# A change to a kernel

A Trainium2 kernel in raw Bass. Each change is traced through the code before it is run; then its result is given, and at the end why.

## The inputs

From the reference program:

~~~python
kernel_name = 'mk_gnn_resnorm_d4_gnn_r8_a44f54'
~~~

The reference program's inputs, by name, type and shape:

~~~text
x: float32 [6250, 128]
src: int32 [206250]
dst: int32 [206250]
edge_attr_64: float32 [206250, 64]
L0_gnn_W1: float32 [320, 128]
L0_gnn_b1: float32 [128]
L0_gnn_W2: float32 [128, 128]
L0_gnn_b2: float32 [128]
L0_gnn_U1: float32 [256, 128]
L0_gnn_c1: float32 [128]
L0_gnn_U2: float32 [128, 128]
L0_gnn_c2: float32 [128]
L0_gnn_gamma: float32 [128]
L0_gnn_beta: float32 [128]
L1_gnn_W: float32 [128, 128]
L1_gnn_att_src: float32 [4, 32]
L1_gnn_att_dst: float32 [4, 32]
L1_gnn_gat_bias: float32 [128]
L1_gnn_skip_W: float32 [128, 128]
L1_gnn_skip_b: float32 [128]
L1_gnn_ln_g: float32 [128]
L1_gnn_ln_b: float32 [128]
L2_gnn_W_src: float32 [128, 128]
L2_gnn_b_src: float32 [128]
L2_gnn_W_dst: float32 [128, 128]
L2_gnn_b_dst: float32 [128]
L2_gnn_W_val: float32 [128, 128]
L2_gnn_b_val: float32 [128]
L2_gnn_attn_l: float32 [4, 32]
L2_gnn_attn_r: float32 [4, 32]
L3_gnn_W: float32 [128, 128]
L3_gnn_att_src: float32 [8, 16]
L3_gnn_att_dst: float32 [8, 16]
L3_gnn_bias: float32 [128]
L3_gnn_gamma: float32 [128]
L3_gnn_beta: float32 [128]
~~~

## The kernel

This version passes the check below. Parts that the changes do not touch are left out, as marked.

~~~python
import concourse.bass as bass
from concourse import mybir
from contextlib import ExitStack
def gnn_program(nc, A, out):
    fp32 = mybir.dt.float32
    i32 = mybir.dt.int32
    ALU = mybir.AluOpType
    ACT = mybir.ActivationFunctionType
    AX = mybir.AxisListType
    P = 128
    N = out.shape[0]
    ED = A["edge_attr_64"].shape[0]
    K = A["src"].shape[2]
    CH = A["src"].shape[0]
    TILES = K * CH
    PAIRS = CH // 2
    GR = -(-K // 2)
    NP = A["x_cols"].shape[1]
    Q = 4
    BLK = Q * P
    NS = NP // BLK
    H, F = 8, 16
    FW = F + 1
    MW = H * FW
    SW = MW + H
    RW = SW + H
    JH = H * K
    S1 = K + 1
    NB = N // 64 + 1
    NBLK = -(-N // P)
    QN = [min(Q, NBLK - Q * s) for s in range(NS)]
    BATCH = [(0, 4), (4, 8), (8, 12), (12, K)]
    HALF = 8
    PARTED = [(0, 6), (6, 11), (11, K)]
    BIG = float(2 ** 100)
    SLOPE = 0.2
    EPS_LN = 1e-5
    PIECES = 4
    PIECE = TILES // PIECES
    JOIN = 2 * H * S1 + 2 * JH
    ctx = ExitStack()
    with ctx:
        def sb(name, shape, dt=fp32):
            return ctx.enter_context(nc.sbuf_tensor(name, shape, dt))
        counters = []
        def sem(name, counter=False):
            s = ctx.enter_context(nc.semaphore(name))
            if counter:
                counters.append(s)
            return s
        def chunk_sem(name):
            return sem(name, counter=True)
        def dram(name, shape, dt=fp32):
            return nc.dram_tensor(name, shape, dt, kind="Internal").ap()
# ... lines 55 to 62 left out
        G = sb("G", [P, 2, K, SW])
# ... lines 64 to 66 left out
        rel = sb("rel", [P, TILES])
        jtab = sb("jtab", [1, CH * GR], i32)
        idx = sb("idx", [P, 2, K], i32)
        EF = HALF * P
# ... lines 71 to 74 left out
        def part(n):
            o = taken[0]
            taken[0] += n
            return shared[:, o:o + n]
        adt = part((NB + 2) * H).rearrange("p (j h) -> p j h", h=H)
        adz = part(GR * (JH + K - 1)).rearrange("p (g c) -> p g c", g=GR)
        marks = part(2 * 3 * P).rearrange("p (b n) -> p b n", b=2)
        join = part(2 * JOIN).rearrange("p (b n) -> p b n", b=2)
# ... lines 83 to 101 left out
        NH = NBLK * H
# ... lines 103 to 112 left out
        def ring(flat, at, count, width=BLK):
            return flat[:, at:at + count * width].rearrange("p (r n) -> p r n", r=count)
# ... lines 115 to 121 left out
        def rowsof(a):
            return a.rearrange("p (q f) -> p q f", f=P)
# ... lines 124 to 136 left out
        head8 = sb("head8", [P, H])
        head4 = sb("head4", [P, H])
        w1e = sb("w1e", [P, 2, P])
        w2u = sb("w2u", [P, P])
        u1 = sb("u1", [P, 2, P])
        u2 = sb("u2", [P, P])
        wsk = sb("wsk", [P, P])
        wext = sb("wext", [P, 3, RW])
        atts = sb("atts", [P, 6, H])
        reps = sb("reps", [P, 6, P])
        biasrep = sb("biasrep", [P, 3, RW])
        b2_u1 = sb("b2_u1", [1, P])
        COL = {n: k for k, n in enumerate(
            ["L0_gnn_c1", "L0_gnn_b2", "L3_gnn_bias", "L3_gnn_gamma", "L3_gnn_beta", "L1_gnn_att_src",
             "L1_gnn_att_dst", "L2_gnn_attn_l", "L2_gnn_attn_r", "L3_gnn_att_src", "L3_gnn_att_dst",
             "L2_gnn_b_src", "L2_gnn_b_dst"])}
        REP = ["L0_gnn_gamma", "L1_gnn_ln_g", "L0_gnn_c2", "L1_gnn_gat_bias", "L0_gnn_beta", "L1_gnn_ln_b"]
        cols = sb("cols", [P, len(COL)])
        def col(name):
            return cols[:, COL[name]:COL[name] + 1]
        acc_flat = acc[:, :, :].rearrange("p w n -> p (w n)")
        TE = K * P + 1
        t_int = acc_flat[0:CH, 0:TE].bitcast(i32)
        t_flt = acc_flat[0:CH, TE:2 * TE]
        t_marks = acc_flat[0:CH, 2 * TE:2 * TE + 3 * K * P].rearrange("p (m n) -> p m n", m=3)
        TO = 2 * TE + 3 * K * P
        t_dst = acc_flat[:, TO:TO + TILES].bitcast(i32)
        TJ = TO + TILES
        t_join = acc_flat[0:CH, TJ:TJ + JOIN]
        t_small = acc_flat[0:CH, TJ + JOIN:TJ + JOIN + 8 * S1].rearrange("p (m k) -> p m k", m=8)
        TW = TJ + JOIN + 8 * S1
        t_skip = acc_flat[:, TW:TW + P]
        SO = 4 * BLK
        wT = scratch[:, SO:SO + 4 * P].rearrange("p (a n) -> p a n", a=4)
        w2t = scratch[:, SO + 4 * P:SO + 5 * P]
        w1 = scratch[:, SO + 5 * P:SO + 7 * P].rearrange("p (a n) -> p a n", a=2)
        b1rep = scratch[:, SO + 7 * P:SO + 8 * P]
        t_bias = scratch[0:1, SO + 8 * P:SO + 8 * P + 3 * RW].rearrange("p (l n) -> p l n", l=3)
        assert SO + 8 * P + 3 * RW <= 2 * K * SW
        assert TW + P <= (NB + 2) * SW
        ps = ctx.enter_context(nc.psum_tensor("ps", [P, 8, BLK], fp32))
        ps_mT = [ps[:, 0, :], ps[:, 1, :]]
        ps_sum = [ps[:, 2 + g // 3, (g % 3) * SW:(g % 3 + 1) * SW] for g in range(GR)]
        ps_pre = [ps[:, 5, :], ps[:, 6, :]]
        ps_sc = [ps[:, 5, b * P:(b + 1) * P] for b in range(2)]
        ps_fac = ps[:, 6, 3 * P:3 * P + 2 * H]
        ps_run = ps[0:1, 6, 0:2 * H * S1]
        ps_col = ps[:, 6, 2 * P:2 * P + 2]
        ps_wgt = ps[:, 7, 0:JH]
        ps_max = ps[:, 7, P:P + JH]
        ps_iota = ps[:, 7, 3 * P:4 * P]
        n_aggT, n_hidden, n_update, n_turned = (ps[:, k, :] for k in range(4))
        n_tab = [ps[:, 4 + k, 0:2 * RW] for k in range(2)]
        n_some = ps[0:NBLK, 4, 0:P]
        n_weighed, n_y_rows, f_relu_rows = ps[:, 0:2, :], ps[:, 6:8, :], ps[:, 4:6, :]
        loaded = sem("inputs_loaded")
        first_loaded = sem("first_inputs_loaded")
        x_loaded = [sem(f"features_loaded{k}") for k in range(4)]
        row0_stored = [sem(f"first_rows_stored{k}") for k in range(4)]
        gather_paced = sem("gather_paced")
        built = sem("constants_built")
        cleared = sem("weights_cleared")
        targets_in = sem("targets_loaded")
        step = sem("vector_setup_step")
        setup_pe = sem("setup_products_ready")
        setup_copied = sem("setup_products_copied")
        tables_in = sem("edge_tables_stored")
        row0_out, row0_ready = sem("first_rows_multiplied"), sem("first_rows_ready")
        btab_out, btab_ready = sem("target_halves_multiplied"), sem("target_halves_ready")
        acc_clear = sem("accumulators_cleared")
        iota_kept = sem("counts_kept")
        adz_clear = sem("padded_scores_cleared")
        gathered = [[sem(f"rows_gathered{m}_{b}") for b in range(2)] for m in range(2)]
        idx_loaded = [sem(f"indices_loaded{b}") for b in range(2)]
        ef_loaded = [sem(f"edge_features_loaded{b}") for b in range(2)]
        marks_loaded = [sem(f"marks_loaded{b}") for b in range(2)]
        memb_ready = chunk_sem("membership_ready")
        turned = [chunk_sem(f"membership_turned{j}") for j in range(4)]
        turned_kept = [chunk_sem(f"membership_turned_kept{j}") for j in range(4)]
        spread_in = [sem(f"targets_spread{b}") for b in range(2)]
        spread_ready = chunk_sem("spread_membership_ready")
        messages = chunk_sem("messages_ready")
        summed = [chunk_sem(f"window_sums_of_part{p}_ready") for p in range(3)]
        added = [chunk_sem(f"window_sums_added{g}") for g in range(GR)]
        pre_ready = [chunk_sem(f"preactivation_ready{j}") for j in range(4)]
        pre_added = [chunk_sem(f"preactivation_added{j}") for j in range(4)]
        hidden = [chunk_sem(f"hidden_ready{j}") for j in range(4)]
        sc_kept = chunk_sem("source_scores_kept")
        sc_ready = chunk_sem("scores_ready")
        sc_copied = chunk_sem("scores_copied")
        adz_ready = chunk_sem("target_scores_padded")
        dst_done = chunk_sem("target_scores_added")
        seg_fwd, seg_all = chunk_sem("segment_maxima_forward"), chunk_sem("segment_maxima_ready")
# ... lines 230 to 258 left out
        CHUNK_ROWS = [slice(0, CH // 16 * 16), slice(CH // 16 * 16, CH)]
        N_LOADS = 16 + len(COL) + len(REP)
        N_BUILT = 11
        XP = [0, 1, 4, 8, NS]
        STEP_TABLES, STEP_ATT = 16, 17
        INNER, OUTER = 2 * NS, 3 * NS
        SLOTS = range(-3, NS + 4)
        PART = 4
        def at(t, late):
            return t - late if 0 <= t - late < NS else None
        def cols_of(s):
            return slice(s * BLK, s * BLK + QN[s] * P)
        def even(s, a, b):
            return acc[:, 8 * s + 1:8 * s + 2 * QN[s]:2, a:b]
        def odd_low(s, a, b):
            return acc[0:64, 8 * s:8 * s + 2 * QN[s] - 1:2, a:b]
        def odd_high(s, a, b):
            return acc[64:P, 8 * s + 2:8 * s + 2 * QN[s] + 1:2, a:b]
        PARTS = [(0, PART * Q), (PART * Q, NBLK)]
        def shares(m, s):
            return sel[:, m, s * Q * H:(s * Q + QN[s]) * H].rearrange("p (q h) -> p q h", h=H)
        def ring_uses(g, count):
            return g // count
        def past(l, c):
            return 2 + CH * l + c
        def gpast(l, c):
            return 2 + CH * (l - 1) + c
        @block.sync
        def _(sp):
            n_in = [0]
            def load(dst, src, s=loaded):
                sp.dma_start(dst, src).then_inc(s, 16)
                n_in[0] += s is loaded
# ... lines 292 to 298 left out
            def load_indices(l, c, b):
                sp.dma_start(idx[:, b, :], A["src"][bass.ds(c, 1), :, :]
                             .rearrange("o p k -> p (o k)")).then_inc(idx_loaded[b], 16)
            def load_edge_features(c, b):
                t0 = c * (K * P)
                sp.dma_start(ef[0:ED, b, :], A["edge_attr_64"][:, bass.ds(t0, EF)]).then_inc(ef_loaded[b], 16)
                sp.dma_start(ef[ED:2 * ED, b, 0:K * P - EF],
                             A["edge_attr_64"][:, bass.ds(t0 + EF, K * P - EF)]).then_inc(ef_loaded[b], 16)
# ... lines 307 to 310 left out
            def store_first(s):
                sp.wait_ge(row0_ready, s + 1)
                sp.dma_start(rows[0][s * BLK:(s + 1) * BLK, :].rearrange("(q p) c -> p q c", p=P),
                             rowsof(scratch[:, (s % 4) * BLK:(s % 4 + 1) * BLK])).then_inc(row0_stored[s % 4], 16)
# ... lines 315 to 347 left out
            def spread_targets(l, c, b):
                sp.dma_start(spread[b].rearrange("p k n -> p (k n)"),
                             rel_all[bass.ds(c, 1), :].to_broadcast([P, K * P])).then_inc(spread_in[b], 16)
            def load_marks(l, c, b):
                sp.dma_start(marks[0:JH, b, :], marks_all[bass.ds(c * K, K), :].unsqueeze(0)
                             .to_broadcast([H, K, 3 * P])).then_inc(marks_loaded[b], 16)
                sp.dma_start(join[0:1, b, :], joins_all[bass.ds(c, 1), :]).then_inc(marks_loaded[b], 16)
            def edges(l, c, b, h, last=False):
                if last:
                    return
                sp.wait_ge(gathered[l // 2][b], 16 * K * (PAIRS * (l % 2) + h + 1))
                load_indices(l, c + 2, b)
                if l == 0:
                    sp.wait_ge(pre_ready[3], past(0, c))
                    load_edge_features(c + 2, b)
                else:
                    sp.wait_ge(dst_done, gpast(l, c))
                    spread_targets(l, c + 2, b)
                    sp.wait_ge(max_ready, gpast(l, c))
                    sp.wait_ge(maxf_ready, gpast(l, c))
                    sp.wait_ge(carry_ready, gpast(l, c))
                    load_marks(l, c + 2, b)
# ... lines 370 to 384 left out
            def store_features(l, s):
                g = NS * l + s
                n, r = QN[s], g % 3
                sp.wait_ge(n_xnew, g + 1)
                sp.dma_start(xrows[l + 1][s * BLK:s * BLK + n * P, :].rearrange("(q p) c -> p q c", p=P),
                             rowsof(s_new[:, r, 0:n * P])).then_inc(xnew_stored[r], 16)
            def store_table(l, s):
                g = NS * l + s
                n, r = QN[s], g % 2
                sp.wait_ge(n_tab_in, g + 1)
                sp.dma_start(rows[l + 1][s * BLK:s * BLK + n * P, :].rearrange("(q p) c -> p q c", p=P),
                             tab[:, r, 0:n, 0:SW]).then_inc(stored[r], 16)
            def node_stage(l):
                sp.wait_ge(summed[2], past(l, CH - 1))
                if l == 0:
                    sp.wait_ge(tables_in, 16 * 10)
# ... lines 401 to 449 left out
        def _(pool):
# ... lines 451 to 477 left out
            def edges(l, c, b, h, early=False):
                pool.wait_ge(idx_loaded[b], 16 * (PAIRS * l + h + 1))
                if not early:
                    pool.wait_ge(messages, past(l, c - 2))
                pool.sem_inc(gather_paced, 1)
                for t in range(K):
                    nc.gpsimd.indirect_dma_start(
                        G[:, b, t, 0:rows[l].shape[1]], None, rows[l],
                        bass.IndirectOffsetOnAxis(idx[:, b, t:t + 1], 0)).then_inc(gathered[l // 2][b], 16)
# ... lines 487 to 533 left out
            for l in range(4):
                if l:
                    pool.wait_ge(summed[2], past(l - 1, CH - 1))
                    node_stage(l - 1)
                    for r in range(2):
# ... lines 539 to 559 left out
        def _(pe):
# ... lines 561 to 592 left out
            def turn(l, c, b, batches):
                if 0 in batches:
                    pe.wait_ge(memb_ready, past(l, c))
                for j in batches:
                    if j < 2:
                        pe.wait_ge(turned_kept[j + 2], past(l, c - 1))
                    else:
                        pe.wait_ge(turned_kept[j - 2], past(l, c))
                    for k in range(*BATCH[j]):
                        o = (k - BATCH[j][0]) * P
# ... lines 603 to 605 left out
            def sums(l, c, b, width, parts):
                if c is not None:
                    pe.wait_ge(added[GR - 1], past(l, c - 1))
                for k in range(K):
                    if l == 0 and k in (0, 4, 8, 12):
                        pe.wait_ge(hidden[k // 4], past(0, c))
                    last = mm(ps_sum[k // 2][:, 0:width], memb[:, b, k * P:(k + 1) * P],
                              msg[:, b, k, 0:width], start=k % 2 == 0, stop=k % 2 == 1 or k == K - 1)
                    for p in range(3):
                        if k + 1 == PARTED[p][1]:
                            last.then_inc(summed[p], 1)
            def window_numbers(c):
                return nc.values_load_multi_w_load_instructions(
                    jtab[0:1, bass.ds(c * GR, GR)], engines=(pe.engine,), min_val=0, max_val=NB - 1,
                    skip_runtime_bounds_check_because="targets are node numbers")[1]
            def pre(c, b, j, win):
                pe.wait_ge(turned_kept[j], past(0, c))
                if j < 2:
                    pe.wait_ge(pre_added[j + 2], past(0, c - 1))
                else:
                    pe.wait_ge(pre_added[j - 2], past(0, c))
                for k in range(*BATCH[j]):
                    o = ps_pre[j % 2][:, (k - BATCH[j][0]) * P:(k - BATCH[j][0] + 1) * P]
                    mm(o, membT[:, k, :], btab[:, bass.ds(win[k // 2], 1), :].rearrange("p o f -> p (o f)"),
                       start=True, stop=False)
                    h = k // HALF
                    last = mm(o, ef[:, b, (k - h * HALF) * P:(k - h * HALF + 1) * P], w1e[:, h, :], start=False, stop=True)
                last.then_inc(pre_ready[j], 1)
            def mlp(c, b, h, ahead=True):
                win = window_numbers(c)
                pe.wait_ge(ef_loaded[b], 32 * (h + 1))
                pre(c, b, 0, win)
                pre(c, b, 1, win)
                if ahead:
                    turn(0, c + 1, 1 - b, (0, 1))
                pre(c, b, 2, win)
                if ahead:
                    turn(0, c + 1, 1 - b, (2,))
                pre(c, b, 3, win)
                if ahead:
                    turn(0, c + 1, 1 - b, (3,))
                sums(0, c, b, P + 1, None)
            def target_scores(l, c, b, k0, k1):
                if k0 == 0:
                    pe.wait_ge(adz_ready, gpast(l, c))
                    pe.wait_ge(spread_ready, gpast(l, c))
                for k in range(k0, k1):
                    last = mm(ps_sc[b][0:JH, :], adz[:, k // 2, K - 1 - k:K - 1 - k + JH], spread[b][:, k, :],
                              start=k == 0, stop=False)
                if k1 == K:
                    last.then_inc(dst_done, 1)
            def attention(l, c, b, ahead=True):
                pe.wait_ge(sc_kept, gpast(l, c))
                mm(ps_sc[b][0:JH, :], sflat[:, :], ident[:, :], start=False, stop=True).then_inc(sc_ready, 1)
                pe.wait_ge(seg_all, gpast(l, c))
                for w, e, s in ((0, P - 1, 1), (1, 0, 0)):
                    last = mm(ps_run[:, w * H * S1:(w + 1) * H * S1].rearrange("p (h k) -> p h k", h=H)[:, :, s:s + K],
                              segm[0:JH, e:e + 1], ident[0:JH, 0:JH].rearrange("p (h k) -> p h k", h=H),
                              start=True, stop=True)
                last.then_inc(ends_out, 1)
                pe.wait_ge(run_kept, gpast(l, c))
                pe.wait_ge(carry_ready, gpast(l, c))
                for w in range(2):
                    last = mm(ps_col[0:JH, w:w + 1], carry[0:1, w * JH:(w + 1) * JH], ones[0:1, 0:1],
                              start=True, stop=True)
                last.then_inc(carry_out, 1)
                if ahead:
                    pe.wait_ge(sc_copied, gpast(l, c))
                    target_scores(l, c + 1, 1 - b, 0, 8)
                if l == 1:
                    pe.wait_ge(maxf_ready, gpast(l, c))
                    nc.tensor.transpose(ps_max, maxf[0:JH, :], ident[0:JH, 0:JH]).then_inc(maxf_turned, 1)
                pe.wait_ge(wgt_ready, gpast(l, c))
                nc.tensor.transpose(ps_wgt, wgt[0:JH, :], ident[0:JH, 0:JH]).then_inc(wgt_turned, 1)
                if ahead:
                    target_scores(l, c + 1, 1 - b, 8, K)
                pe.wait_ge(fac_less, gpast(l, c))
                mm(ps_fac, memb[0:1, b, 0:P], factor[0:1, 2 * H:4 * H], start=True, stop=True).then_inc(fac_out, 1)
                pe.wait_ge(messages, past(l, c))
                if l == 1:
                    pe.wait_ge(maxf_kept, gpast(l, c))
                sums(l, c, b, SW if l == 1 else MW, None)
            def edges(l, c, b, h, ahead=True):
                if l == 0:
                    mlp(c, b, h, ahead)
                else:
                    attention(l, c, b, ahead)
            def turn_means(s):
                pe.wait_ge(n_agg, s + 1)
                if s:
                    pe.wait_ge(n_aggT_in, s)
                for q in range(QN[s]):
                    last = nc.tensor.transpose(n_aggT[:, q * P:(q + 1) * P], acc[:, 2 * (Q * s + q) + 1, 0:P], ident[:, :])
                last.then_inc(n_aggT_out, 1)
            def hidden_products(s):
                d = cols_of(s)
                n = QN[s] * P
                if s:
                    pe.wait_ge(n_hid_in, s)
                mm(n_hidden[:, 0:n], u1[:, 0, :], xT[:, d], start=True, stop=False)
                pe.wait_ge(n_aggT_in, s + 1)
                mm(n_hidden[:, 0:n], w2u[:, :], s_agg[:, s % 2, 0:n], start=False, stop=False)
                if s == 0:
                    pe.wait_ge(n_some_row, 32)
                mm(n_hidden[:, 0:n], b2_u1[0:1, :], some_row[0:1, d], start=False, stop=True).then_inc(n_hid_out, 1)
            def update(l, s):
                g = NS * l + s
                if l == 0:
                    pe.wait_ge(n_hid_in, s + 1)
                if s:
                    pe.wait_ge(n_var[0], g)
                for q in range(QN[s]):
                    f = slice(q * P, (q + 1) * P)
                    if l == 0:
                        last = mm(n_update[:, f], s_hid[:, s % 2, f], u2[:, :], start=True, stop=True)
                    else:
                        mm(n_update[:, f], xT[:, s * BLK + q * P:s * BLK + (q + 1) * P], wsk[:, :],
                           start=True, stop=False)
                        last = mm(n_update[:, f], ones[0:1, :], reps[0:1, 3, :], start=False, stop=True)
                last.then_inc(n_upd, 1)
# ... lines 726 to 764 left out
            for l in range(4):
                if l:
                    pe.wait_ge(added[GR - 1], past(l - 1, CH - 1))
                    node_stage(l - 1)
                    pe.wait_ge(n_tab_in, NS * l)
# ... lines 770 to 772 left out
                if l:
                    target_scores(l, 0, 0, 0, K)
                else:
                    turn(0, 0, 0, (0, 1, 2, 3))
                edges(l, 0, 0, 0)
                with pe.Fori(0, PAIRS - 1) as i:
                    edges(l, 2 * i + 1, 1, i)
                    edges(l, 2 * i + 2, 0, i + 1)
                edges(l, CH - 1, 1, PAIRS - 1, ahead=False)
            for s in range(NS):
                pe.wait_ge(b_feat, s + 1)
# ... lines 784 to 798 left out
        def _(act):
            def copy(dst, src):
                return nc.scalar.activation(dst, src, ACT.Copy)
# ... lines 802 to 814 left out
            def keep_turned(l, c, j):
                act.wait_ge(turned[j], past(l, c))
                if l == 0:
                    act.wait_ge(pre_ready[j], past(l, c - 1))
                k0, k1 = BATCH[j]
                copy(membT[:, k0:k1, :], ps_mT[j % 2][:, 0:(k1 - k0) * P].rearrange("p (k n) -> p k n", k=k1 - k0)
                     ).then_inc(turned_kept[j], 1)
            def window_numbers(c):
                return nc.values_load_multi_w_load_instructions(
                    jtab[0:1, bass.ds(c * GR, GR)], engines=(act.engine,), min_val=0, max_val=NB - 1,
                    skip_runtime_bounds_check_because="targets are node numbers")[1]
            def pad_scores(l, c):
                win = window_numbers(c)
                act.wait_ge(dst_done, gpast(l, c - 1))
                for g in range(GR):
                    last = copy(adz[:, g, K - 1:K - 1 + JH].rearrange("p (h k) -> p h k", k=K)[:, :, 0],
                                adt[:, bass.ds(win[g] + 1, 1), :].rearrange("p o h -> p (o h)"))
                last.then_inc(adz_ready, 1)
            def relu(c, b, j):
                act.wait_ge(pre_added[j], past(0, c))
                m = msg[:, b, BATCH[j][0]:BATCH[j][1], 0:P]
                nc.scalar.activation(m, m, ACT.Relu).then_inc(hidden[j], 1)
            def mlp(c, b, ahead=True):
                for j in range(4):
                    relu(c, b, j)
                    if ahead and j == 1:
                        keep_turned(0, c + 1, 0)
                        keep_turned(0, c + 1, 1)
                    if ahead and j > 1:
                        keep_turned(0, c + 1, j)
            def attention(l, c, b, h, ahead=True):
                act.wait_ge(gathered[l // 2][b], 16 * K * (PAIRS * (l % 2) + h + 1))
                copy(sflat[:, :].rearrange("p (h k) -> p h k", h=H),
                     G[:, b, :, MW:SW].rearrange("p k h -> p h k")).then_inc(sc_kept, 1)
                if ahead:
                    pad_scores(l, c + 1)
                act.wait_ge(seg_fwd, gpast(l, c))
                copy(pair_sm[0:JH, 0:P], ps_sc[b][0:JH, :]).then_inc(sc_copied, 1)
                act.wait_ge(fac_diff, gpast(l, c))
                nc.scalar.activation(factor[0:1, 2 * H:3 * H], factor[0:1, 2 * H:3 * H], ACT.Exp).then_inc(fac_exp, 1)
                if l == 1:
                    act.wait_ge(maxf_turned, gpast(l, c))
                    copy(msg[:, b, :, MW:SW].rearrange("p k h -> p h k"),
                         ps_max.rearrange("p (h k) -> p h k", h=H)).then_inc(maxf_kept, 1)
                act.wait_ge(diff_ready, gpast(l, c))
                nc.scalar.activation(wgt[0:JH, :], diff[0:JH, :], ACT.Exp).then_inc(wgt_ready, 1)
            def edges(l, c, b, h, ahead=True):
                if l == 0:
                    mlp(c, b, ahead)
                else:
                    attention(l, c, b, h, ahead)
            def normalise(dst, src, k, r, n, signal):
                for q in range(n):
                    f = slice(q * P, (q + 1) * P)
                    last = nc.scalar.activation(dst[:, f], src[:, f], ACT.Identity, bias=shift[:, k, r, q:q + 1],
                                                scale=rstd[:, k, r, q:q + 1])
                last.then_inc(signal, 1)
            def keep_means(s):
                act.wait_ge(n_aggT_out, s + 1)
                if s >= 2:
                    act.wait_ge(n_hid_out, s - 1)
                n = QN[s] * P
                copy(s_agg[:, s % 2, 0:n], n_aggT[:, 0:n]).then_inc(n_aggT_in, 1)
            def keep_hidden(s):
                act.wait_ge(n_hid_out, s + 1)
                if s >= 2:
                    act.wait_ge(n_upd, s - 1)
                n = QN[s] * P
                nc.scalar.activation(s_hid[:, s % 2, 0:n], n_hidden[:, 0:n], ACT.Relu,
                                     bias=col("L0_gnn_c1")).then_inc(n_hid_in, 1)
            def inner(l, s):
                g = NS * l + s
                act.wait_ge(n_shift[0], g + 1)
                if s >= 2:
                    act.wait_ge(n_var[1], g - 1)
                normalise(n_y_rows[:, g % 2, :], s_r[:, g % 2, :], 0, g % 2, QN[s], n_y)
# ... lines 891 to 898 left out
            def keep_rows(l, s):
                g = NS * l + s
                act.wait_ge(n_newT, g + 1)
                copy(xT[:, cols_of(s)], n_turned[:, 0:QN[s] * P]).then_inc(n_kept, 1)
# ... lines 903 to 912 left out
            def own_weights(part):
                j0, j1 = PARTS[part]
                act.wait_ge(n_dm, part + 1)
                e = sel[:, :, j0 * H:j1 * H]
                nc.scalar.activation(e, e, ACT.Exp).then_inc(n_w, 1)
# ... lines 918 to 944 left out
            for l in range(4):
                if l:
                    act.wait_ge(added[GR - 1], past(l - 1, CH - 1))
                    node_stage(l - 1)
                    act.wait_ge(n_adt, NS * l)
# ... lines 950 to 956 left out
                with act.Fori(0, PAIRS - 1) as i:
                    edges(l, 2 * i + 1, 1, i)
                    edges(l, 2 * i + 2, 0, i + 1)
                edges(l, CH - 1, 1, PAIRS - 1, ahead=False)
            for s in range(NS):
                act.wait_ge(n_newT, OUTER + s + 1)
# ... lines 963 to 966 left out
            def batch_normalise(s):
                if s >= 2:
                    act.wait_ge(f_res, s - 1)
                n = QN[s] * P
                nc.scalar.activation(f_relu_rows[:, s % 2, 0:n], acc_flat[:, s * BLK:s * BLK + n], ACT.Relu, bias=bnsc[:, 1:2],
                                     scale=bnsc[:, 0:1]).then_inc(f_relu, 1)
            def last_rows(s):
                g = INNER + s
                act.wait_ge(n_shift[0], g + 1)
                if s >= 3:
                    act.wait_ge(xnew_stored[g % 3], 16 * ring_uses(g, 3))
                normalise(s_new[:, g % 3, :], ps[:, s % 2, :], 0, s % 2, QN[s], n_xnew)
# ... lines 979 to 986 left out
        def _(dve):
# ... lines 988 to 990 left out
            def link(ins):
                done[0] += 1
                ins.then_inc(step, 1)
                dve.wait_ge(step, done[0])
# ... lines 995 to 997 left out
            def first_rows(s):
                dve.wait_ge(row0_out, s + 1)
                if s >= 4:
                    dve.wait_ge(row0_stored[s % 4], 16 * (s // 4))
                tt(rowsof(scratch[:, (s % 4) * BLK:(s % 4 + 1) * BLK]), rowsof(ps[:, s % 2, :]),
                   b1rep.unsqueeze(1).to_broadcast([P, Q, P]), ALU.add).then_inc(row0_ready, 1)
# ... lines 1004 to 1010 left out
            link(nc.vector.tensor_copy(rel[:, :], t_dst))
            def make_membership(l, c, b):
                for p in range(3):
                    k0, k1 = PARTED[p]
                    n = k1 - k0
                    r = rel[:, bass.ds(c * K + k0, n)].unsqueeze(2).to_broadcast([P, n, P])
                    w = ps_iota.unsqueeze(1).to_broadcast([P, n, P])
                    dve.wait_ge(summed[p], past(l, c - 2))
                    last = tt(memb[:, b, k0 * P:k1 * P].rearrange("p (k n) -> p k n", k=n), r, w, ALU.is_equal)
                last.then_inc(memb_ready, 1)
            def late_setup():
                dve.wait_ge(built, N_BUILT)
                for k, (m, name) in enumerate(((head4, "L1_gnn_att_src"), (head4, "L1_gnn_att_dst"), (head4, "L2_gnn_attn_l"),
                                               (head4, "L2_gnn_attn_r"), (head8, "L3_gnn_att_src"), (head8, "L3_gnn_att_dst"))):
                    o = ts(atts[:, k, :], m[:, :], col(name), None, ALU.mult)
                link(tt(reps[:, 3, :], reps[:, 3, :], t_skip, ALU.add))
# ... lines 1027 to 1059 left out
            def extend_weights():
# ... lines 1061 to 1066 left out
                nc.vector.tensor_copy(biasrep[:, :, :].rearrange("p l n -> p (l n)"), ps[:, 7, 0:3 * RW]).then_inc(setup_copied, 1)
            def window_numbers(c):
                return nc.values_load_multi_w_load_instructions(
                    jtab[0:1, bass.ds(c * GR, GR)], engines=(dve.engine,), min_val=0, max_val=NB - 1,
                    skip_runtime_bounds_check_because="targets are node numbers")[1]
            def keep_factor(l, c):
                dve.wait_ge(fac_out, gpast(l, c))
                ts(fspread[:, :], ps_fac, 1.0, None, ALU.add).then_inc(fac_spread, 1)
            def rescale(l, c, win):
                dve.wait_ge(fac_spread, gpast(l, c))
                two = acc[:, bass.ds(win[0], 2), :]
                dve.wait_ge(added[GR - 1], past(l, c - 1))
                if l == 1:
                    tt(two[:, :, MW:SW], two[:, :, MW:SW], fspread[:, H:2 * H].unsqueeze(1).to_broadcast([P, 2, H]), ALU.mult)
                a = two[:, :, 0:MW].rearrange("p w (h c) -> p w h c", h=H)
                tt(a, a, fspread[:, 0:H].unsqueeze(1).unsqueeze(3).to_broadcast([P, 2, H, FW]), ALU.mult).then_inc(fac_used, 1)
            def add_sums(l, c, win, g0, g1):
                width = (P + 1, SW, MW, MW)[l]
                for g in range(g0, g1):
                    if g == 0 and l:
                        dve.wait_ge(fac_used, gpast(l, c))
                    else:
                        dve.wait_ge(added[g - 1], past(l, c) if g else past(l, c - 1))
                    a = acc[:, bass.ds(win[g] + 1, 1), 0:width].rearrange("p o n -> p (o n)")
                    tt(a, a, ps_sum[g][:, 0:width], ALU.add).then_inc(added[g], 1)
            def mlp(c, b, h, prev=True, ahead=True):
                if ahead:
                    make_membership(0, c + 1, 1 - b)
                if prev:
                    win = window_numbers(c - 1)
                    dve.wait_ge(summed[2], past(0, c - 1))
                    add_sums(0, c - 1, win, 0, GR)
                dve.wait_ge(gathered[0][b], 16 * K * (h + 1))
                for j in range(4):
                    k0, k1 = BATCH[j]
                    dve.wait_ge(pre_ready[j], past(0, c))
                    o = tt(msg[:, b, k0:k1, 0:P], G[:, b, k0:k1, 0:P],
                           ps_pre[j % 2][:, 0:(k1 - k0) * P].rearrange("p (k f) -> p k f", k=k1 - k0),
                           ALU.add)
                    o.then_inc(pre_added[j], 1)
                dve.wait_ge(pre_added[3], past(0, c))
                dve.sem_inc(messages, 1)
            def hk(a):
                return a.rearrange("p (h k) -> p h k", h=H)
            def spread_membership(l, b, h):
                dve.wait_ge(spread_in[b], 16 * (PAIRS * (l - 1) + h + 1))
                ts(spread[b][:, :, :], spread[b][:, :, :], number[:, 0:1], None, ALU.is_equal).then_inc(spread_ready, 1)
            def attention(l, c, b, h, prev=True, ahead=True):
                if ahead:
                    spread_membership(l, 1 - b, h + b)
                    make_membership(l, c + 1, 1 - b)
                brk, nf, nl = (marks[0:JH, b, m * P:(m + 1) * P] for m in range(3))
                sm = segm[0:JH, :]
                dve.wait_ge(marks_loaded[b], 32 * (PAIRS * (l - 1) + h + 1))
                dve.wait_ge(sc_ready, gpast(l, c))
                scan(sm, brk, ps_sc[b][0:JH, :], -BIG, ALU.add, ALU.max).then_inc(seg_fwd, 1)
                if prev:
                    win = window_numbers(c - 1)
                    keep_factor(l, c - 1)
                dve.wait_ge(seg_fwd, gpast(l, c))
                body = segm[0:JH, 0:P - 1][:, ::-1]
                scan(body, marks[0:JH, b, 1:P][:, ::-1], body, segm[0:JH, P - 1:P], ALU.add, ALU.max).then_inc(seg_all, 1)
                if prev:
                    dve.wait_ge(summed[2], past(l, c - 1))
                    rescale(l, c - 1, win)
                    add_sums(l, c - 1, win, 0, 3)
                HS = H * S1
                fwd, bwd = runs[0:1, 0:HS], runs[0:1, HS:2 * HS]
                dve.wait_ge(ends_out, gpast(l, c))
                dve.wait_ge(seg_all, gpast(l, c))
                scan(fwd, join[0:1, b, 0:HS], ps_run[:, 0:HS], -BIG, ALU.add, ALU.max).then_inc(run_fwd, 1)
                scan(bwd[:, ::-1], join[0:1, b, HS:2 * HS][:, ::-1], ps_run[:, HS:2 * HS][:, ::-1], -BIG,
                     ALU.add, ALU.max).then_inc(run_back, 1)
                dve.wait_ge(run_fwd, gpast(l, c))
                dve.wait_ge(run_back, gpast(l, c))
                nc.vector.tensor_copy(hk(ps_run[:, 0:HS])[:, :, 0], hk(fwd)[:, :, K]).then_inc(run_kept, 1)
                both = runs[0:1, 0:2 * (HS + 1)].rearrange("p (w n) -> p w n", w=2)[:, :, 0:HS]
                both = both.rearrange("p w (h k) -> p w h k", h=H)[:, :, :, 0:K]
                tt(carry[0:1, :].rearrange("p (w h k) -> p w h k", w=2, h=H), both,
                   join[0:1, b, 2 * HS:JOIN].rearrange("p (w h k) -> p w h k", w=2, h=H), ALU.add).then_inc(carry_ready, 1)
                dve.wait_ge(carry_ready, gpast(l, c))
                if prev:
                    dve.wait_ge(fac_spread, gpast(l, c - 1))
                c0 = hk(carry[0:1, 0:JH])[:, :, 0]
                nc.vector.tensor_copy(factor[0:1, 0:H], c0).then_inc(fac_max, 1)
                tt(factor[0:1, H:2 * H], c0, hk(bwd)[:, :, 0], ALU.max).then_inc(fac_raw, 1)
                dve.wait_ge(fac_max, gpast(l, c))
                dve.wait_ge(fac_raw, gpast(l, c))
                f2 = factor[0:1, 0:2 * H]
                stt(f2, f2, SLOPE, f2, ALU.mult, ALU.max).then_inc(fac_soft, 1)
                dve.wait_ge(fac_soft, gpast(l, c))
                tt(factor[0:1, 2 * H:3 * H], factor[0:1, 0:H], factor[0:1, H:2 * H], ALU.subtract).then_inc(fac_diff, 1)
                if prev:
                    add_sums(l, c - 1, win, 3, 5)
                top = pair_sm[0:JH, P:2 * P]
                dve.wait_ge(carry_out, gpast(l, c))
                stt(top, nf, ps_col[0:JH, 0:1], sm, ALU.add, ALU.max).then_inc(max_first, 1)
                dve.wait_ge(max_first, gpast(l, c))
                stt(top, nl, ps_col[0:JH, 1:2], top, ALU.add, ALU.max).then_inc(max_ready, 1)
                dve.wait_ge(max_ready, gpast(l, c))
                if l == 1:
                    stt(maxf[0:JH, :], brk, -1.0 / BIG, top, ALU.mult, ALU.mult).then_inc(maxf_ready, 1)
                    dve.wait_ge(maxf_ready, gpast(l, c))
                else:
                    dve.sem_inc(maxf_ready, 1)
                dve.wait_ge(sc_copied, gpast(l, c))
                both = pair_sm[0:JH, :]
                stt(both, both, SLOPE, both, ALU.mult, ALU.max).then_inc(softened, 1)
                dve.wait_ge(softened, gpast(l, c))
                tt(diff[0:JH, :], pair_sm[0:JH, 0:P], top, ALU.subtract).then_inc(diff_ready, 1)
                dve.wait_ge(fac_exp, gpast(l, c))
                ts(factor[0:1, 2 * H:3 * H], factor[0:1, 2 * H:3 * H], 1.0, None, ALU.subtract).then_inc(fac_less, 1)
                if prev:
                    add_sums(l, c - 1, win, 5, GR)
                dve.wait_ge(wgt_turned, gpast(l, c))
                tt(msg[:, b, :, 0:MW].rearrange("p k (h f) -> p k h f", h=H),
                   G[:, b, :, 0:MW].rearrange("p k (h f) -> p k h f", h=H),
                   ps_wgt.rearrange("p (h k) -> p k h", h=H).unsqueeze(3).to_broadcast([P, K, H, FW]),
                   ALU.mult).then_inc(messages, 1)
            def edges(l, c, b, h, prev=True, ahead=True):
                if l == 0:
                    mlp(c, b, h, prev, ahead)
                else:
                    attention(l, c, b, h, prev, ahead)
            def finish_edges(l):
                win = window_numbers(CH - 1)
                if l:
                    keep_factor(l, CH - 1)
                    rescale(l, CH - 1, win)
                dve.wait_ge(summed[0], past(l, CH - 1))
                add_sums(l, CH - 1, win, 0, 3)
                dve.wait_ge(summed[2], past(l, CH - 1))
                add_sums(l, CH - 1, win, 3, GR)
                dve.wait_ge(added[GR - 1], past(l, CH - 1))
            count = [0]
            def then(ins):
                count[0] += 1
                ins.then_inc(nvec, 1)
                dve.wait_ge(nvec, count[0])
            def moments(src, k, r, n, signal):
                for q in range(n):
                    o = nc.vector.bn_stats(stats[:, q, :], src[:, q * P:(q + 1) * P])
                then(o)
                for q in range(n):
                    o = nc.vector.bn_aggr(mv[:, k, r, q, :], stats[:, q, :])
                then(o)
                ts(varn[:, k, r, 0:n], mv[:, k, r, 0:n, 1], EPS_LN, None, ALU.add).then_inc(signal, 1)
            def shifts(k, r, n, ready, value, signal):
                dve.wait_ge(ready, value)
                stt(shift[:, k, r, 0:n], mv[:, k, r, 0:n, 0], -1.0, rstd[:, k, r, 0:n], ALU.mult,
                    ALU.mult).then_inc(signal, 1)
            def of_heads(a, n=F):
                return a.rearrange("p q (h f) -> p q h f", h=H)[:, :, :, 0:n]
            def all_sums(dst, a, j0, j1, step=1):
                def cols_at(p0, p1, i):
                    v = acc[p0:p1, 2 * j0 + i:2 * j1 + i - 1:2, :]
                    return v[:, :, a] if step == 1 else v[:, :, 0:MW].rearrange("p j (h f) -> p j h f", h=H)[:, :, :, a]
                tt(dst[0:64], cols_at(0, 64, 1), cols_at(0, 64, 0), ALU.add)
                then(tt(dst[64:P], cols_at(64, P, 1), cols_at(64, P, 2), ALU.add))
            def both_halves(s, a, b):
                e = even(s, a, b)
                tt(e[0:64], e[0:64], odd_low(s, a, b), ALU.add)
                then(tt(e[64:P], e[64:P], odd_high(s, a, b), ALU.add))
                return e
            def by_head(a):
                return a.rearrange("p (j h) -> p j h", h=H)
            def counts_of_all():
                nc.vector.memset(adt[0:64, 2 * NBLK:2 * NBLK + 1, :], 0.0)
                number, inverse, some = (counts[:, m, :] for m in range(3))
                all_sums(number, P, 0, NBLK)
                then(ts(inverse, number, 1.0, None, ALU.max))
                then(nc.vector.reciprocal(inverse, inverse))
                tt(some, number, inverse, ALU.mult).then_inc(n_counts, 1)
# ... lines 1240 to 1274 left out
            def weighed(e, w, dst=None):
                n = w.shape[1]
                f = of_heads(e)
                return tt(f if dst is None else dst, f, w.unsqueeze(3).to_broadcast([P, n, H, F]), ALU.mult)
            def wide(a, n):
                return a.rearrange("p (q h f) -> p q h f", q=n, h=H)
            def weights_of(s):
                return zsum[:, s * Q * H:(s * Q + QN[s]) * H].rearrange("p (q h) -> p q h", h=H)
            def means(s):
                e = both_halves(s, 0, P)
                inv = counts[:, 1, s * Q:s * Q + QN[s]].unsqueeze(2).to_broadcast([P, QN[s], P])
                tt(e, e, inv, ALU.mult).then_inc(n_agg, 1)
            def shared_sums(s):
                g = NS + s
                weighed(both_halves(s, 0, MW), shares(1, s), wide(n_weighed[:, g % 2, 0:QN[s] * P], QN[s])).then_inc(n_agg, 1)
# ... lines 1290 to 1320 left out
            def value_sums(s):
                g = NS * 2 + s
                weighed(both_halves(s, 0, MW), weights_of(s), wide(n_weighed[:, g % 2, 0:QN[s] * P], QN[s])).then_inc(n_agg, 1)
# ... lines 1324 to 1361 left out
                        if s is not None:
                            shifts(0, g % 2, QN[s], n_rstd[0], g + 1, n_shift[0])
                        s = at(t, -2)
                        if s is not None:
                            (means, shared_sums)[l](s)
                        s = at(t, 0)
                        if s is not None:
                            residual(l, s)
                    else:
                        if s is not None:
                            residual(l, s)
                        s = at(t, 2)
                        if s is not None:
                            table(l, s)
                        s = at(t, 0)
                        if s is not None:
                            shifts(1, g % 2, QN[s], n_rstd[1], g + 1, n_shift[1])
                        s = at(t, -1)
                        if s is not None:
                            value_sums(s)
            for l in range(4):
                if l:
                    node_stage(l - 1)
                    nc.vector.memset(adz[:, :, :], 0.0).then_inc(adz_clear, 1)
                    nc.vector.memset(factor[0:1, 3 * H:4 * H], -1.0).then_inc(row_clear, 1)
                    nc.vector.memset(ps_run, -BIG).then_inc(row_clear, 1)
                    dve.wait_ge(row_clear, 2 * l)
                if l == 0:
                    tables()
                    dve.wait_ge(loaded, 16 * N_LOADS)
                    late_setup()
                    assert done[0] == STEP_ATT, done
                    extend_weights()
                    for k in range(4):
                        dve.wait_ge(row0_stored[k], 16 * len(range(k, NS, 4)))
                    link(nc.vector.memset(msg[:, :, :, P:P + 1], 1.0))
                    dve.wait_ge(built, N_BUILT)
                    dve.wait_ge(btab_ready, NBLK // 4 + 1)
                else:
                    dve.wait_ge(n_adt, NS * l)
                nc.vector.tensor_copy(ps_iota, iota[:, :]).then_inc(iota_kept, 1)
                dve.wait_ge(iota_kept, l + 1)
                if l:
                    spread_membership(l, 0, 0)
                make_membership(l, 0, 0)
                if l == 0:
                    edges(l, 0, 0, 0, prev=False)
                    dve.wait_ge(tables_in, 16 * 10)
                nc.vector.memset(acc[:, :, :], 0.0).then_inc(acc_clear, 1)
                dve.wait_ge(acc_clear, l + 1)
                if l:
                    edges(l, 0, 0, 0, prev=False)
                with dve.Fori(0, PAIRS - 1) as i:
                    edges(l, 2 * i + 1, 1, i)
                    edges(l, 2 * i + 2, 0, i + 1)
                edges(l, CH - 1, 1, PAIRS - 1, ahead=False)
                finish_edges(l)
            inverse_weights(1e-16, 1e-30, 0)
            for t in SLOTS:
                if t == 0:
                    inverse_weights(1e-16, 1e-30, 1)
                s = at(t, -2)
                if s is not None:
                    if s >= 2:
                        dve.wait_ge(n_newT, OUTER + s - 1)
                    weighed(both_halves(s, 0, MW), weights_of(s),
                            wide(s_t[:, s % 2, 0:QN[s] * P], QN[s])).then_inc(b_feat, 1)
                s = at(t, 0)
                if s is not None:
                    dve.wait_ge(b_in, s + 1)
                    o = nc.vector.bn_stats(bnst[:, s, :], acc_flat[:, s * BLK:min((s + 1) * BLK, N)])
            then(o)
            then(nc.vector.bn_aggr(bnmv[:, :], bnst[:, :, :].rearrange("p k s -> p (k s)")))
            ts(bnsc[:, 0:1], bnmv[:, 1:2], EPS_LN, None, ALU.add).then_inc(bn_var, 1)
            dve.wait_ge(bn_rstd, 1)
            then(tt(bnsc[:, 0:1], bnsc[:, 0:1], col("L3_gnn_gamma"), ALU.mult))
            then(tt(bnsc[:, 2:3], bnmv[:, 0:1], bnsc[:, 0:1], ALU.mult))
            tt(bnsc[:, 1:2], col("L3_gnn_beta"), bnsc[:, 2:3], ALU.subtract).then_inc(bn_ready, 1)
            for t in SLOTS:
                s = at(t, 0)
                if s is not None:
                    dve.wait_ge(n_newT, OUTER + NS + s + 1)
                    moments(ps[:, s % 2, :], 0, s % 2, QN[s], n_var[0])
                s = at(t, -2)
                if s is not None:
                    n = QN[s] * P
                    dve.wait_ge(f_relu, s + 1)
                    if s >= 2:
                        dve.wait_ge(n_newT, OUTER + NS + s - 1)
                    stt(s_t[:, s % 2, 0:n], xT[:, cols_of(s)], 2.0, f_relu_rows[:, s % 2, 0:n], ALU.mult,
                        ALU.add).then_inc(f_res, 1)
# ... lines 1453 to 1455 left out
def _lay(a, pad, value):
    import numpy as np
    return np.pad(a, [(0, pad)] + [(0, 0)] * (a.ndim - 1), constant_values=value)
def kernel(**inputs):
# ... lines 1460 to 1462 left out
    P, K = 128, 13
# ... lines 1464 to 1485 left out
    before = np.concatenate([np.full((1, 1), -1, rows.dtype), rows[:-1, -1:]])
# ... lines 1487 to 1490 left out
    for name, v in arrays.items():
        aps[name] = nc.dram_tensor(f"in_{name}", v.shape, mybir.dt.from_np(v.dtype), kind="ExternalInput").ap()
        fed[f"in_{name}"] = v
    out = nc.dram_tensor("out", (n, P), mybir.dt.float32, kind="ExternalOutput").ap()
# ... lines 1495 to 1498 left out
~~~

## The check

Each version is built for the chip and then run in the instruction-level simulator with its race detector on. The run must end, and the outputs must be finite and agree with the reference within bounds. A version can fail by a data race, a semaphore race, a deadlock, NaN or inf, wrong values, a read of memory that it has not written, or a refusal by the build. The simulator fills memory that was never written with NaN and refuses most reads of bytes that still belong to an earlier tile.

## Change 1, to the kernel above

~~~diff
--- before.py
+++ after.py
@@ -649,6 +649,7 @@
                 if k0 == 0:
                     pe.wait_ge(adz_ready, gpast(l, c))
                     pe.wait_ge(spread_ready, gpast(l, c))
+                    pe.wait_ge(sc_copied, gpast(l, c - 2))
                 for k in range(k0, k1):
                     last = mm(ps_sc[b][0:JH, :], adz[:, k // 2, K - 1 - k:K - 1 - k + JH], spread[b][:, k, :],
                               start=k == 0, stop=False)
@@ -657,12 +658,16 @@
             def attention(l, c, b, ahead=True):
                 pe.wait_ge(sc_kept, gpast(l, c))
                 mm(ps_sc[b][0:JH, :], sflat[:, :], ident[:, :], start=False, stop=True).then_inc(sc_ready, 1)
+                if ahead:
+                    target_scores(l, c + 1, 1 - b, 0, 5)
                 pe.wait_ge(seg_all, gpast(l, c))
                 for w, e, s in ((0, P - 1, 1), (1, 0, 0)):
                     last = mm(ps_run[:, w * H * S1:(w + 1) * H * S1].rearrange("p (h k) -> p h k", h=H)[:, :, s:s + K],
                               segm[0:JH, e:e + 1], ident[0:JH, 0:JH].rearrange("p (h k) -> p h k", h=H),
                               start=True, stop=True)
                 last.then_inc(ends_out, 1)
+                if ahead:
+                    target_scores(l, c + 1, 1 - b, 5, 9)
                 pe.wait_ge(run_kept, gpast(l, c))
                 pe.wait_ge(carry_ready, gpast(l, c))
                 for w in range(2):
@@ -670,15 +675,13 @@
                               start=True, stop=True)
                 last.then_inc(carry_out, 1)
                 if ahead:
-                    pe.wait_ge(sc_copied, gpast(l, c))
-                    target_scores(l, c + 1, 1 - b, 0, 8)
+                    target_scores(l, c + 1, 1 - b, 9, K)
                 if l == 1:
                     pe.wait_ge(maxf_ready, gpast(l, c))
                     nc.tensor.transpose(ps_max, maxf[0:JH, :], ident[0:JH, 0:JH]).then_inc(maxf_turned, 1)
                 pe.wait_ge(wgt_ready, gpast(l, c))
                 nc.tensor.transpose(ps_wgt, wgt[0:JH, :], ident[0:JH, 0:JH]).then_inc(wgt_turned, 1)
-                if ahead:
-                    target_scores(l, c + 1, 1 - b, 8, K)
+                pe.wait_ge(memb_ready, past(l, c))
                 pe.wait_ge(fac_less, gpast(l, c))
                 mm(ps_fac, memb[0:1, b, 0:P], factor[0:1, 2 * H:4 * H], start=True, stop=True).then_inc(fac_out, 1)
                 pe.wait_ge(messages, past(l, c))
@@ -1112,24 +1115,27 @@
                 dve.wait_ge(spread_in[b], 16 * (PAIRS * (l - 1) + h + 1))
                 ts(spread[b][:, :, :], spread[b][:, :, :], number[:, 0:1], None, ALU.is_equal).then_inc(spread_ready, 1)
             def attention(l, c, b, h, prev=True, ahead=True):
+                if prev:
+                    win = window_numbers(c - 1)
                 if ahead:
                     spread_membership(l, 1 - b, h + b)
-                    make_membership(l, c + 1, 1 - b)
+                make_membership(l, c, b)
+                if prev:
+                    keep_factor(l, c - 1)
+                    rescale(l, c - 1, win)
+                    dve.wait_ge(summed[0], past(l, c - 1))
+                    add_sums(l, c - 1, win, 0, 3)
                 brk, nf, nl = (marks[0:JH, b, m * P:(m + 1) * P] for m in range(3))
                 sm = segm[0:JH, :]
                 dve.wait_ge(marks_loaded[b], 32 * (PAIRS * (l - 1) + h + 1))
                 dve.wait_ge(sc_ready, gpast(l, c))
                 scan(sm, brk, ps_sc[b][0:JH, :], -BIG, ALU.add, ALU.max).then_inc(seg_fwd, 1)
-                if prev:
-                    win = window_numbers(c - 1)
-                    keep_factor(l, c - 1)
                 dve.wait_ge(seg_fwd, gpast(l, c))
                 body = segm[0:JH, 0:P - 1][:, ::-1]
                 scan(body, marks[0:JH, b, 1:P][:, ::-1], body, segm[0:JH, P - 1:P], ALU.add, ALU.max).then_inc(seg_all, 1)
                 if prev:
-                    dve.wait_ge(summed[2], past(l, c - 1))
-                    rescale(l, c - 1, win)
-                    add_sums(l, c - 1, win, 0, 3)
+                    dve.wait_ge(summed[1], past(l, c - 1))
+                    add_sums(l, c - 1, win, 3, 4)
                 HS = H * S1
                 fwd, bwd = runs[0:1, 0:HS], runs[0:1, HS:2 * HS]
                 dve.wait_ge(ends_out, gpast(l, c))
@@ -1156,8 +1162,6 @@
                 stt(f2, f2, SLOPE, f2, ALU.mult, ALU.max).then_inc(fac_soft, 1)
                 dve.wait_ge(fac_soft, gpast(l, c))
                 tt(factor[0:1, 2 * H:3 * H], factor[0:1, 0:H], factor[0:1, H:2 * H], ALU.subtract).then_inc(fac_diff, 1)
-                if prev:
-                    add_sums(l, c - 1, win, 3, 5)
                 top = pair_sm[0:JH, P:2 * P]
                 dve.wait_ge(carry_out, gpast(l, c))
                 stt(top, nf, ps_col[0:JH, 0:1], sm, ALU.add, ALU.max).then_inc(max_first, 1)
@@ -1177,7 +1181,8 @@
                 dve.wait_ge(fac_exp, gpast(l, c))
                 ts(factor[0:1, 2 * H:3 * H], factor[0:1, 2 * H:3 * H], 1.0, None, ALU.subtract).then_inc(fac_less, 1)
                 if prev:
-                    add_sums(l, c - 1, win, 5, GR)
+                    dve.wait_ge(summed[2], past(l, c - 1))
+                    add_sums(l, c - 1, win, 4, GR)
                 dve.wait_ge(wgt_turned, gpast(l, c))
                 tt(msg[:, b, :, 0:MW].rearrange("p k (h f) -> p k h f", h=H),
                    G[:, b, :, 0:MW].rearrange("p k (h f) -> p k h f", h=H),
@@ -1403,8 +1408,8 @@
                 dve.wait_ge(iota_kept, l + 1)
                 if l:
                     spread_membership(l, 0, 0)
-                make_membership(l, 0, 0)
                 if l == 0:
+                    make_membership(0, 0, 0)
                     edges(l, 0, 0, 0, prev=False)
                     dve.wait_ge(tables_in, 16 * 10)
                 nc.vector.memset(acc[:, :, :], 0.0).then_inc(acc_clear, 1)
~~~

### Trace

1. The diff, in order.
- PE `target_scores`: a new wait `sc_copied >= gpast(l, c - 2)` before the first product into `ps_sc[b]`.
- PE `attention`: products 0..4 for chunk c+1 move to just after the `sc_ready` matmul, 5..8 to after `ends_out`, and 9..12 to after `carry_out`. The wait `sc_copied >= gpast(l, c)` goes, and a `memb_ready` wait is added before `ps_fac`.
- DVE `attention` head: `window_numbers`, `keep_factor`, `rescale` and `add_sums` 0..2 move ahead of the forward scan. `make_membership` now builds c, not c+1.
- DVE, later: `add_sums` 3 after the backward scan, the 3..4 call removed, and 4..6 after `fac_less`.
- Layer start: `make_membership(l, 0, 0)` only for l == 0.

2. Does `memb_ready` still count correctly? `past(l, c)` is 2 + CH*l + c. In layer 0 chunk 0 is built before the loop and `mlp` builds c+1 while `ahead`, giving CH increments. In later layers each `attention` call, chunks 0, 1, ..., CH-1, builds exactly one, again CH. The PE waits for `past(l, c)` before `ps_fac` reads `memb[0:1, b, 0:P]`. `sums` comes after `messages`, which the DVE raises later in the same call. Balanced.

3. Is `memb[:, b]` overwritten while in use? Its previous user is chunk c-2. `make_membership(l, c, b)` waits for each `summed[p] >= past(l, c-2)`. For c = 0 this is CH*l, met by the previous layer. The `ps_fac` read of c-2 precedes those sums on the PE. Closed.

4. Does the moved membership read of `ps_iota` meet bank 7 writes? `ps_wgt`, `ps_max` and `ps_iota` share bank 7. Before leaving chunk c-1 the DVE waited for `wgt_turned`, so the PE transposes of c-1 are finished. The ACT copy of `ps_max` precedes the Exp that raised `wgt_ready`, and that queue is FIFO. The next bank 7 transposes need `maxf_ready` or `wgt_ready` of c, both after this membership. No overlap in bank 7.

5. Do the moved additions read a bank that the PE still fills? `ps_sum[g]` is in bank 2 + g//3. After `summed[0]` (k = 5), g 0..2 are complete and bank 2 is left alone; k = 6..12 write banks 3 and 4. `add_sums(3, 4)` waits for `summed[1]`, raised at k = 10, although k = 11 still writes `ps_sum[5]` in bank 3. The question is whether that product can run beside the read. The DVE has by then passed `sc_ready >= gpast(l, c)`, whose matmul stands after `sums(c-1)` on the PE. The Trainium skill's tensor engine page says that matmuls start and complete in program order, so k = 11 and k = 12 are done. Closed. g = 6 in bank 4 also has `summed[2]`.

6. Is the `added` chain kept? g = 0 waits for `fac_used`, g = 1, 2 for their predecessors, g = 3 for `added[2]`, and g = 4, 5, 6 for 3, 4, 5. Every g is added once. `rescale` waits for `added[6]` of c-2 through `past(l, c-1-1)`. `sums(c)` waits for `added[6]` of c-1, raised before the DVE raises `messages` for c. `keep_factor(c-1)` precedes the factor writes of c. Counts and order hold.

7. Can the early waits form a cycle? At chunk c the PE waits for `adz_ready` and `spread_ready` of c+1 before it makes `ends_out(c)`. ACT `pad_scores(l, c + 1)` needs `dst_done(c)`, already raised, and comes before its `seg_fwd` wait. The DVE does `spread_membership` of c+1 at the head of its call, and the SP loads that spread after `dst_done(c-1)`. `keep_factor(c-1)` needs `fac_out(c-1)`, which precedes chunk c on the PE. `summed[0]` of c-1 needs `messages(c-1)`, already given. Chunk 0 has `prev=False`; the last has `ahead=False`. No cycle appears.

8. Is the accumulation in `ps_sc` intact? Chunk c's group ends with the `stop=True` product onto `sflat`. Only then does k = 0 of c+1 start with `start=True`. That clears the written bits of bank 5 but leaves data, and chunk c has no further product. Its own group then accumulates k = 1..12, with other products only in banks 2, 3, 4, 6 and 7. The new wait at c-2 protects the same bytes: for layer 1, chunk 2 it is `gpast(1, 0)` = 2, the copy of chunk 0. Byte by byte the two halves are safe.

9. Is the bank safe as well? `ps_sc = [ps[:, 5, b * P:(b + 1) * P] for b in range(2)]` puts both halves in bank 5, columns 0..127 and 128..255, on partitions from 0 to JH-1 = 103. Layer 1, c = 0, b = 0: the PE raises `sc_ready` = 2 and next issues `target_scores(l, 1, 1, 0, 5)`, writing bank 5 columns 128..255. Its waits are `adz_ready` and `spread_ready` for chunk 1, and `sc_copied >= gpast(1, -1)` = 1. None follows chunk 0's scan. Meanwhile the DVE passes `sc_ready` and runs `scan(sm, brk, ps_sc[b][0:JH, :], ...)`, reading bank 5 columns 0..127.

10. Could another edge order that pair? `spread_ready` of chunk 1 is raised by `spread_membership` at the DVE head, before the scan. `adz_ready` comes from ACT before its `seg_fwd` wait. So both release the PE without the scan. After `seg_fwd`, the ACT `copy(pair_sm[0:JH, 0:P], ps_sc[b][0:JH, :])` also reads bank 5, while products 5..8 wait only for `seg_all`, which the DVE raises without reference to `sc_copied`. A middle trip, c = 5, b = 1, is alike: writes to columns 0..127 against reads of columns 128..255, with the PE asking only for the copy of chunk 4. On the last trip `ahead=False`, so only that call lacks the overlap. The removed `pe.wait_ge(sc_copied, gpast(l, c))` was the edge that kept PE writes behind both readers.

11. Does disjointness of columns excuse it? The Trainium skill's PSUM page says that two engines on one bank and quadrant collide whatever the columns, with wrong data for the reader, and asks for semaphores by bank. Partitions 0..103 share all four quadrants.

12. Left-out lines of `node_stage` and `turn` do not bear on this. Space is unchanged. The membership, sums and counters hold; the fault met first should be the unordered bank 5 access at chunk 0 of layer 1, PE write against DVE scan, with the ACT copy next. The forecast is a PSUM bank conflict reported as a data race.

Verdict before the run: it fails with a data race (chance of passing: 12 in 100).

### Result

The version failed with a data race.

~~~text
PsumBankConflict: PSUM bank conflict (core 0): PE WRITE(ps) and the earlier DVE READ(ps) both use PSUM bank 5, partitions 0-31, and nothing orders them: the earlier instruction is DVE instruction #2158 and engine PE is only synchronized with DVE instructions through #2154.
Prior Instruction I-7605 : DVE TensorScalarPtr wait:S[scores_ready]>=2 out=[dt.float32@shared_set+4086:[[14592, 104], [1, 128]]] in=[dt.float32@shared_set+1612:[[14592, 104], [1, 128]], -1267650600228229400000000000000, dt.float32@ps_set+2560:[[4096, 104], [1, 128]]] op0=AluOpType.add reverse0=False op1=AluOpType.max reverse1=False apply_transpose=False is_tensor_scalar_addr=False is_scalar_tensor_tensor=True is_tensor_tensor_scan=True negate_second_output=False  update:S[segment_maxima_forward]++1
Current Instruction I-3072 :  PE Matmult wait:S[scores_copied]>=1 out=[dt.float32@ps_set+2688:[[4096, 104], [1, 128]]] in=[dt.float32@shared_set+5265:[[14592, 128], [1, 128]], dt.float32@shared_set+812:[[14592, 128], [1, 104]]] start_tensor_calc=True stop_tensor_calc=False tile_size=(128, 128) tile_position=(0, 0) 
~~~

## Trying a fix

Steps 9 to 11 found this fault. DVE I-7605, the scan waiting `scores_ready>=2`, reads `ps_set+2560`; PE I-3072, waiting only `scores_copied>=1`, writes `ps_set+2688`. At 512 words a bank, both are bank 5, at columns 0 and 128. A repair needs separate banks for adjacent chunks.

~~~diff
--- before.py
+++ after.py
@@ -179,5 +179,5 @@
         ps_sum = [ps[:, 2 + g // 3, (g % 3) * SW:(g % 3 + 1) * SW] for g in range(GR)]
         ps_pre = [ps[:, 5, :], ps[:, 6, :]]
-        ps_sc = [ps[:, 5, b * P:(b + 1) * P] for b in range(2)]
+        ps_sc = [ps[:, k, 0:P] for k in (5, 0)]
         ps_fac = ps[:, 6, 3 * P:3 * P + 2 * H]
         ps_run = ps[0:1, 6, 0:2 * H * S1]
~~~

Chunk c's readers and chunk c+1's products now use different banks, and `sc_copied` of c-2 still guards reuse of each. Bank 0 is otherwise `ps_mT[0]` in layer 0 and node-stage space. `adz_ready` and `spread_ready` for chunk 1 follow ACT's and DVE's node stages; the last copy precedes the next node stage. No allocation or semaphore count changes. The remaining risks are a left-out bank 0 use and a second ordering fault in the moved additions; both look small. Chance of passing: 85 in 100.

The patched version passed the check.

The pass confirms that the patched version meets no conflict in the simulator; it was not run on a chip. The patch cures the fault and gives up none of the change. "A repair needs separate banks" is too strong: the removed `sc_copied` wait, put before the first of the moved products, would also order the pair, at the cost of the overlap. The forecast's list for bank 0 omits `first_rows` and `last_rows`, which use `ps[:, s % 2, :]`. The node stages are partly left out, so that part was likely, not checked.

## Why change 1 failed

The Trainium skill's PSUM page gives the deciding rule: two engines on one bank and quadrant collide, even at disjoint columns. Before the change, `pe.wait_ge(sc_copied, gpast(l, c))` put the PE's writes behind the ACT copy, and so behind the scan through `seg_fwd`.

On a chip an overlap in time raises an error and mostly corrupts the read, so harm is possible there (not run).

The trace in hindsight. The forecast of a PSUM bank conflict was right. Steps 9 to 11 decided it, and the message bears them out. Step 10's second pair, the PE writes against the ACT copy of `ps_sc[b]`, was not reported, since the run stopped at the scan; it is likely real by the same missing edge. The patched version does not have it, because adjacent chunks' scores lie in different banks, 5 and 0. Its pass supports steps 2 to 7 on membership, sums, counters and waits in the simulator. It does not test step 8 on two score groups in one bank, since the two halves no longer share one.

To carry over. When a change lets the PE fill one half of a double buffer while other engines read the other half, check whether the two halves share a PSUM bank and quadrant; a wait that protects only the same columns does not order the bank and quadrant.
